# A change to a kernel

A Trainium2 kernel in raw Bass. Each change is traced through the code before it is run; then its result is given, and at the end why.

## The inputs

From the reference program:

~~~python
kernel_name = 'mk_flamingo_gated_d2_seqx_r4_f7d096'
~~~

The reference program's inputs, by name, type and shape:

~~~text
x: float32 [1, 2048, 256]
ctx_2048: float32 [1, 1601, 512]
mask_BxS2_if0: int32 [1, 1601]
mask_BxS2_ik0: int32 [1, 1601]
g_xattn: float32 [2]
g_ffn: float32 [2]
L0_xattn_W_in: float32 [256, 256]
L0_xattn_b_in: float32 [256]
L0_xattn_g_res: float32 [256]
L0_xattn_g_init: float32 [512]
L0_ffn_router_w: float32 [256, 8]
L0_ffn_router_b: float32 [8]
L0_ffn_w1: float32 [8, 256, 2048]
L0_ffn_w2: float32 [8, 1024, 256]
L1_xattn_b: float32 [1]
L1_ffn_rw1: float32 [256, 1024]
L1_ffn_rb1: float32 [1024]
L1_ffn_rw2: float32 [1024, 8]
L1_ffn_rb2: float32 [8]
L1_ffn_w1: float32 [8, 256, 1024]
L1_ffn_b1: float32 [8, 1024]
L1_ffn_w2: float32 [8, 1024, 256]
L1_ffn_b2: float32 [8, 256]
~~~

## The kernel

This version passes the check below. Parts that the changes do not touch are left out, as marked.

~~~python
from contextlib import ExitStack
import numpy as np
import concourse.bass as bass
from concourse import mybir
F32 = mybir.dt.float32
F32R = mybir.dt.float32r
I32 = mybir.dt.int32
U32 = mybir.dt.uint32
BF16 = mybir.dt.bfloat16
ALU = mybir.AluOpType
ACT = mybir.ActivationFunctionType
AX = mybir.AxisListType
P = 128
D = 256
T = 2048
NC = T // P
S2 = 1601
NK = 13
REM = S2 - 12 * P
E = 8
FF = 1024
NT0 = T // P + E - 1
NT1 = 2 * T // P + E - 1
EPS = 1e-5
MASKED = -1e30
BEYOND = -3e38
C_ID, C_L, C_L2, C_U, C_ONE = 0, 128, 256, 384, 512
# ... lines 28 to 34 stand in the diff
    a = np.exp(-dt)
    j = np.arange(P)
    gap = (j[None, :] - j[:, None]).astype(np.float64)
    c[:, C_ID:C_ID + P] = np.eye(P)
    c[:, C_L:C_L + P] = np.where(gap >= 0, np.power(a, np.maximum(gap, 0)), 0.0)
    c[:, C_L2:C_L2 + P] = np.power(a, np.minimum(gap + P, 60.0))
# ... lines 41 to 54 left out
class Chain:
    def __init__(self, sem):
        self.sem, self.n = sem, 0
    def step(self, e, made):
        self.n += 1
        made.then_inc(self.sem, 1)
        e.wait_ge(self.sem, self.n)
def build(nc, cst, x, ctx_2048, plen, kmask, g_xattn, g_ffn, W_in, b_in, g_res, g_init, rw0, rb0, w01, w02,
          att_b, rw1, rb1, rw2, rb2, w11, w12, b12, out):
    es = ExitStack()
    with es:
        def sb(name, shape, dt=F32):
            return es.enter_context(nc.sbuf_tensor(name, shape, dt))[:, :]
        def sem(name):
            return es.enter_context(nc.semaphore(name))
        X = sb("X", [P, NC * D]).rearrange("p (c d) -> p c d", d=D)
        WS = [sb(f"WS{i}", [P, 6144]) for i in range(2)]
        KS = sb("KS", [P, E * NK * P], F32R).rearrange("p (h k) -> p h k", h=E)
        V = sb("V", [P, NK * D]).rearrange("p (c d) -> p c d", d=D)
        Z0 = sb("Z0", [P, 4096])
        Z1 = sb("Z1", [P, 4096])
        QS = [sb(f"QS{i}", [P, 2048], F32R).rearrange("p (h q) -> p h q", h=4) for i in range(2)]
        AK = [sb(f"AK{i}", [P, 1024], F32R).rearrange("p (h c) -> p h c", h=8) for i in range(2)]
        AU = [sb(f"AU{i}", [P, 512], F32R).rearrange("p (h c) -> p h c", h=4) for i in range(2)]
# ... lines 79 to 93 stand in the diff
            assert at[0] <= SMN, at[0]
            return SM[:, at[0] - n:at[0]]
        ident, ones = CT[:, C_ID:C_ID + P], CT[:, C_ONE:C_ONE + P]
        gates, tg, attb, gres = sm(4), sm(4), sm(1), sm(2)
        rw0s, rb0s, rb1s, rw2s, rb2s = sm(16), sm(8), sm(8), sm(64), sm(8)
        ssk, ssv, rs, mb = sm(NK), sm(NK), sm(NK), sm(NK)
        st6, mv, rst, rst2, nh = sm(NC * 6), sm(NC * 2), sm(NC), sm(NC), sm(16)
        flag = sm(4)
# ... lines 102 to 110 stand in the diff
        hoh = sm(NK * NC).rearrange("p (j c) -> p j c", c=NC)
        LOH = Z0[:, 2304:2304 + NK * P].rearrange("p (j q) -> p j q", q=P)
        iota128 = CT[:, C_I128:C_I128 + P]
        Win = Z0[:, 0:512].rearrange("p (k n) -> p k n", k=2)
# ... lines 115 to 121 stand in the diff
        XN, XT = HIN, HT
        FXL = [Z0[:, 256 * i:256 * i + 256] for i in range(2)]
        FXT = [Z0[:, 512 + 256 * i:768 + 256 * i] for i in range(2)]
# ... lines 125 to 131 stand in the diff
        MP = [Z0[:, 3328 + 16 * i:3344 + 16 * i] for i in range(2)]
        MX = Z0[:, 3360:3364]
        RT = Z0[:, 3368:3384]
        GR0 = [WS[1][:, 2048 + 256 * i:2304 + 256 * i] for i in range(NC)]
        PT = [Z1[:, 512 * i:512 * i + 512] for i in range(8)]
        PT += [WS[0][:, 2048 + 512 * i:2560 + 512 * i] for i in range(8)]
        ACC = [WS[i][:, 0:2048] for i in range(2)]
        PIECE = 402
        XR = [Z1[:, 256 * i:256 * i + 256] for i in range(4)]
        XG = [Z1[:, 1024 + 1024 * i:2048 + 1024 * i].rearrange("p (k q) -> p k q", k=2) for i in range(2)]
        HR = [Z1[:, 3072 + 512 * i:3584 + 512 * i] for i in range(2)]
        LT = Z0[0:8, 2048:2560]
# ... lines 144 to 168 stand in the diff
        a_silu, v_h, a_h = sem("a_silu"), sem("v_h"), sem("a_h")
        v_x2, v_qn, p_q, t_q, a_q, t_pc, v_pc, v_m, t_m, a_m = (
            sem(n) for n in ("v_x2", "v_qn", "p_q", "t_q", "a_q", "t_pc", "v_pc", "v_m", "t_m", "a_m"))
        t_s, a_p, p_acc, t_v, a_ot, a_rec, t_rec, v_rt, t_ot, v_ot, v_x3 = (
# ... lines 173 to 181 stand in the diff
        def val_done(n, kc, hh):
            before = 80 * n + 4 * kc + 4 * max(0, (kc - 1) // 2)
            return before + hh + (5 if kc and kc % 2 == 0 else 1)
# ... lines 185 to 217 left out
        def _(e):
            def turned(ring, key, ins, done):
# ... lines 220 to 222 left out
                if ring["free"].get(b):
                    e.wait_ge(*ring["free"][b])
# ... lines 225 to 270 left out
            for c in range(NC + 1):
                if c < NC:
                    e.wait_ge(v_xn, c + 1)
# ... lines 274 to 276 left out
                    e.transpose(PB[4 + c % 2][:, P:2 * P], XN[c % 4][:, P:2 * P], ident).then_inc(t_xn, 1)
# ... lines 278 to 284 left out
                             stop=True).then_inc(t_lg, 1)
            def ranks(l):
                n = E * NC * (1 + l)
# ... lines 288 to 294 stand in the diff
            e.matmul(PB[4][:, 0:1], CT[0:1, C_ONE:C_ONE + P], flag[0:1, 1:2], start=True, stop=True).then_inc(t_flag, 1)
            def experts(l, nt, ring, extra):
                up_n = 2 * FF if l == 0 else FF
                def turn_x(i):
                    e.wait_ge(d_xl[l][i % 2], landed(i, 2))
                    turned(ring, ("x", l, i), [FXL[i % 2][:, k * P:k * P + P] for k in range(2)],
                           (a_tr[l], ring["n"] + 1)).then_inc(t_tr[l], 1)
                    bank_of["xt", l, i] = ring["n"]
                def up(c):
                    i, n = divmod(c, 2)
                    w = WS[i % 2][:, 0:2 * up_n].rearrange("p (k n) -> p k n", k=2)
                    if n == 0:
                        e.wait_ge(a_tr[l], bank_of["xt", l, i])
                        e.wait_ge(d_up[l][i % 2], landed(i, 2))
# ... lines 309 to 320 left out
                def down(c):
# ... lines 322 to 325 left out
                    if n == 0:
                        e.wait_ge(d_down[l][i % 2], landed(i, 2))
                        if i >= 2:
                            e.wait_ge(v_y[l], i - 1)
# ... lines 330 to 343 left out
            def keys(c):
                if c % 2 == 0 and 1 <= c // 2 <= NK:
                    k = c // 2 - 1
                    e.wait_ge(v_ka, k + 1)
                    for f in range(2):
                        t = turned(ring0, ("k", k, f), [AK[k % 2][:, 4 * f + h, :].bitcast(F32) for h in range(4)],
                                   (a_tr[0], ring0["n"] + 1))
                        t.then_inc(t_tr[0], 1)
# ... lines 352 to 401 left out
            def values(n, kc):
# ... lines 403 to 407 left out
                for hh in range(4):
                    e.matmul(PB[6][32 * hh:32 * hh + 32, :], V[:, kc, (4 * hf + hh) * 32:(4 * hf + hh) * 32 + 32],
                             PT[(g + hh) % 16], start=kc == 0, stop=kc == NK - 1,
                             tile_position=(0, 32 * hh)).then_inc(t_v, 1)
# ... lines 412 to 434 left out
            for g in range(4):
                for t4 in range(4):
                    c = 4 * g + t4
                    e.wait_ge(v_xr, c + 1)
                    turned(ring, ("xr", c), [XR[c % 4][:, k * P:k * P + P] for k in range(2)],
                           (v_xg, c + 1)).then_inc(t_xr, 1)
                for f in range(9):
                    if f < 8:
# ... lines 443 to 445 left out
                        if m == 0:
                            e.wait_ge(d_rw1, 16)
# ... lines 448 to 460 left out
                    c = 4 * g + t4
                    t = e.transpose(PB[7][:, c * E:c * E + E], LT[:, t4 * P:t4 * P + P], ident[0:8, 0:8])
# ... lines 463 to 468 stand in the diff
        def _(e):
            def stats(c):
                vc.step(e, e.bn_stats(st6[:, 6 * c:6 * c + 6], X[:, c, :]))
                e.bn_aggr(mv[:, 2 * c:2 * c + 2], st6[:, 6 * c:6 * c + 6]).then_inc(vc.sem, 1)
                vc.n += 1
            def inv_std(a=0, b=NC):
                e.wait_ge(vc.sem, vc.n)
                e.tensor_scalar(rst[:, a:b], var[:, a:b], EPS, None, ALU.add).then_inc(v_pw, 1)
            e.memset(CK[:, 12, :], 0.0).then_inc(v_pad, 1)
            e.memset(V[:, 12, :], 0.0).then_inc(v_pad, 1)
# ... lines 479 to 495 left out
            e.tensor_tensor(LOH, lo.unsqueeze(2).broadcast_to([P, NK, P]),
                            iota128.unsqueeze(1).broadcast_to([P, NK, P]), ALU.is_equal).then_inc(v_loh, 1)
# ... lines 498 to 507 left out
            e.scalar_tensor_tensor(cn[:, 15:16], CT[:, C_LAST:C_LAST + 1], wrp[:, 2:3], cn[:, 15:16],
                                   ALU.mult, ALU.add).then_inc(v_cn, 1)
# ... lines 510 to 516 left out
            e.tensor_scalar(rs, rs, 1.0 / (2 * D), EPS, ALU.mult, ALU.add).then_inc(v_pw, 1)
            e.wait_ge(p_pw, 1)
            vc.step(e, e.tensor_scalar(rs, rs, float(np.float32(np.exp(-0.001))), None, ALU.mult))
            def evac_dep(c):
                e.wait_ge(t_dep, c + 1)
                if c >= 2:
                    e.wait_ge(d_dep[c % 2], landed(c - 2, 2))
                e.tensor_tensor(DR[c % 2], PB[6 + c % 2][:, 0:D], bIB, ALU.add).then_inc(v_dep, 1)
            e.wait_ge(d_small, 192)
            for c in range(NK):
                if c >= 3:
                    e.wait_ge(t_dep, c - 1)
                e.scalar_tensor_tensor(U3[c % 3], CK[:, c, :], rs[:, c:c + 1], gIB, ALU.mult, ALU.mult).then_inc(v_u, 1)
# ... lines 530 to 539 left out
            e.tensor_scalar(rst2, rst2, EPS, None, ALU.add).then_inc(v_pw, 1)
            e.wait_ge(p_pw, 3)
            vc.step(e, e.tensor_tensor(rst2, rst2, rst, ALU.mult))
            for k in range(2):
                e.tensor_scalar(Win[:, k, :], Win[:, k, :], gres[:, k:k + 1], None, ALU.mult).then_inc(v_win, 1)
            for c in range(NC + 2):
                if c < NC:
                    if c >= 4:
                        e.wait_ge(t_hin, c - 3)
                    e.tensor_scalar(HIN[c % 4], X[:, c, :], mean[:, c:c + 1], rst2[:, c:c + 1], ALU.subtract,
                                    ALU.mult).then_inc(v_hin, 1)
                b = c - 2
                if 0 <= b < NC:
                    e.wait_ge(t_h, b + 1)
                    e.wait_ge(d_dg[b % 4], landed(b, 4))
# ... lines 555 to 557 left out
                    e.scalar_tensor_tensor(X[:, b, :], DG[b % 4], tg[:, 0:1], X[:, b, :], ALU.mult,
                                           ALU.add).then_inc(v_x1, 1)
                    e.wait_ge(v_x1, b + 1)
                    stats(b)
            def route(l, rb, nt, logits):
                picks = 1 + l
                cc = NC * picks
# ... lines 565 to 577 left out
                if picks == 1:
                    e.tensor_tensor(a3, l3, m1.unsqueeze(2).broadcast_to([P, NC, E]), ALU.subtract).then_inc(v_la[l], 1)
                    e.wait_ge(a_ex[l], 1)
                    vc.step(e, e.tensor_reduce(pr[:, 0:NC], a3, AX.X, ALU.add))
                    vc.step(e, e.reciprocal(pr[:, 0:NC], pr[:, 0:NC]))
                else:
                    vc.step(e, e.scalar_tensor_tensor(l3, oh[:, 0:NC, :], -3.0e38, l3, ALU.mult, ALU.add))
                    pick(1, m2)
                    e.tensor_tensor(tt, m2, m1, ALU.subtract).then_inc(v_la[l], 1)
                    e.wait_ge(a_ex[l], 1)
# ... lines 588 to 590 left out
                e.tensor_scalar(pr[:, 0:cc], pr[:, 0:cc], tg[:, 2 + l:3 + l], None, ALU.mult).then_inc(v_oh[l], 1)
                e.wait_ge(t_rank[l], 1)
                seg = CT[:, C_SEG:C_SEG + n] if picks == 2 else CT[:, C_SEG16:C_SEG16 + n]
                vc.step(e, e.tensor_tensor_scan(inc[:, 0:n], seg, PB[5][:, 0:n], 0.0, ALU.mult, ALU.add))
                vc.step(e, e.tensor_tensor(rk[:, 0:n], inc[:, 0:n], PB[5][:, 0:n], ALU.subtract))
                vc.step(e, e.tensor_tensor(rk[:, 0:n], rk[:, 0:n], PB[4][:, 0:n], ALU.add))
# ... lines 597 to 631 stand in the diff
            vc.step(e, e.tensor_copy(MBH[:, 0:NK], mb))
            vc.step(e, e.tensor_tensor(MBH[:, NK:2 * NK], mb, MBH[:, 0:NK].bitcast(F32), ALU.subtract))
            vc.step(e, e.tensor_copy(ssk, mski))
            e.tensor_reduce(flag[:, 0:1], ssk, AX.X, ALU.max).then_inc(v_flag, 1)
            e.wait_ge(t_flag, 1)
            e.tensor_reduce(flag[0:1, 1:2], PB[4][0:1, 0:P], AX.X, ALU.max).then_inc(v_flag, 1)
            e.wait_ge(t_flag, 2)
            e.tensor_scalar(flag[:, 2:3], PB[4][:, 0:1], 32.0 ** -0.5, None, ALU.mult).then_inc(v_flag, 1)
            e.wait_ge(v_flag, 3)
            def experts(l, nt, extra):
                def gated(c):
                    h = FS[c % 4]
                    e.wait_ge(t_up[l], 2 * c + 2)
                    e.wait_ge(a_silu, c + 1)
                    e.tensor_tensor(h, h, PB[2 * (c % 2) + 1], ALU.mult).then_inc(v_h, 1)
                def out_row(i):
                    y = PB[6 + i % 2][:, 0:D]
                    e.wait_ge(t_down[l], 2 * i + 2)
# ... lines 650 to 659 stand in the diff
                    if c >= 2 and c % 2 == 0:
                        out_row((c - 2) // 2)
                    extra(c)
            def keys(c):
                if c % 2 == 1 and c // 2 < NK:
# ... lines 665 to 669 left out
                    if k >= 2:
                        e.wait_ge(t_tr[0], bank_of["kt", k - 2, 1])
                    e.tensor_copy(a[:, :, 0:32], k3).then_inc(vc.sem, 1)
                    vc.n += 1
                    e.tensor_copy(a[:, :, 32:64], k3)
                    for j, o in ((0, 96), (1, 98)):
                        e.tensor_copy(a[:, :, o:o + 1], MBH[:, j * NK + k:j * NK + k + 1].bitcast(F32)
                                      .unsqueeze(1).broadcast_to([P, E, 1]))
                    e.wait_ge(vc.sem, vc.n)
# ... lines 679 to 686 stand in the diff
                e.tensor_scalar(rst2[:, a:b], rst[:, a:b], flag[:, 2:3], None, ALU.mult).then_inc(v_qn, 1)
            def split(j):
# ... lines 689 to 695 left out
                e.tensor_tensor(au[:, :, 99:100], MX.unsqueeze(2), au[:, :, 97:98].bitcast(F32),
                                ALU.subtract).then_inc(v_m, 1)
# ... lines 698 to 721 left out
            def into_x(n, part):
# ... lines 723 to 727 left out
                elif part == 1:
                    e.wait_ge(t_ot, n + 1)
                    e.wait_ge(v_rt, n + 1)
                    e.tensor_tensor(OT.rearrange("p (g d) -> p g d", d=32),
                                    PB[bank_of["o", n]].rearrange("p (g d) -> p g d", d=32),
                                    RT.unsqueeze(2).broadcast_to([P, 16, 32]), ALU.mult).then_inc(v_ot, 1)
                elif part == 2:
                    e.wait_ge(v_ot, n + 1)
                    e.scalar_tensor_tensor(v, OT.rearrange("p (c d) -> p c d", c=4), tg[:, 1:2], v, ALU.mult,
                                           ALU.add).then_inc(v_x3, 1)
                elif part >= 4 and hf:
                    e.wait_ge(v_x3, n + 1)
# ... lines 740 to 750 left out
            e.wait_ge(t_v, 640)
            for g in range(4):
                for t4 in range(4):
# ... lines 754 to 759 stand in the diff
                    if g >= 2:
                        e.wait_ge(t_hr, 8 * (g - 2) + 8)
                    e.tensor_copy(XG[g % 2][:, :, t4 * P:t4 * P + P],
                                  PB[bank_of["xr", c]][:, 0:D].rearrange("p (k q) -> p k q", k=2)).then_inc(v_xg, 1)
                e.wait_ge(t_lm, 8 * g + 8)
                if g:
                    e.wait_ge(t_lt, g)
# ... lines 767 to 786 stand in the diff
            e.dma_start(CK[:, 0:12, :], ctx_2048[0:12 * P, 0:D].rearrange("(c p) d -> p c d", p=P)).then_inc(d_ctx, 16)
            e.wait_ge(v_pad, 2)
            e.dma_start(CK[0:REM, 12, :], ctx_2048[12 * P:S2, 0:D]).then_inc(d_ctx, 16)
            e.dma_start(V[:, 0:12, :], ctx_2048[0:12 * P, D:2 * D].rearrange("(c p) d -> p c d", p=P)).then_inc(d_ctx, 16)
            e.dma_start(V[0:REM, 12, :], ctx_2048[12 * P:S2, D:2 * D]).then_inc(d_ctx, 16)
# ... lines 792 to 802 stand in the diff
                e.activation(PB[4][:, 0:D], CK[:, c, :], ACT.Square, accum_out=ssk[:, c:c + 1]).then_inc(a_ss, 1)
                e.activation(PB[5][:, 0:D], V[:, c, :], ACT.Square, accum_out=ssv[:, c:c + 1]).then_inc(a_ss, 1)
                e.wait_ge(a_ss, 2 * c + 2)
            for c in range(NC):
# ... lines 807 to 809 left out
                e.activation(HT[c % 4], PB[4 + c % 2][:, 0:D], ACT.Copy).then_inc(a_ht, 1)
            for c in range(NC):
                e.wait_ge(t_xn, c + 1)
                if c >= 4:
                    e.wait_ge(t_lg, c - 3)
                e.activation(XT[c % 4], PB[4 + c % 2][:, 0:D], ACT.Copy).then_inc(a_xt, 1)
            e.wait_ge(v_la[0], 1)
            e.activation(la, la, ACT.Exp).then_inc(a_ex[0], 1)
            def experts(l, nt, extra):
                def turn_x(i):
                    e.wait_ge(t_tr[l], bank_of["xt", l, i])
                    if i >= 2:
                        e.wait_ge(t_up[l], (2 - l) * 2 * (i - 1))
                    e.activation(FXT[i % 2], PB[bank_of["x", l, i]][:, 0:D], ACT.Copy).then_inc(a_tr[l], 1)
                def gated(c):
                    i, n = divmod(c, 2)
                    e.wait_ge(t_up[l], 2 * c + 1 if l == 0 else c + 1)
                    if c >= 4:
                        e.wait_ge(t_down[l], c - 3)
                    if l == 0:
                        e.activation(FS[c % 4], PB[2 * (c % 2)], ACT.Silu).then_inc(a_silu, 1)
                    else:
                        for j in range(4):
                            o = 2 * FF + 4 * n + j
                            t = e.activation(FS[c % 4][:, j * P:j * P + P], PB[c % 4][:, j * P:j * P + P], ACT.Silu,
                                             bias=WS[i % 2][:, o:o + 1])
                        t.then_inc(a_h, 1)
                turn_x(0)
                for c in range(2 * nt + 1):
                    if c < 2 * nt:
                        gated(c)
                    if c % 2 == 0 and c // 2 + 1 < nt:
                        turn_x(c // 2 + 1)
                    extra(c)
            def keys(c):
                if c % 2 == 0 and 1 <= c // 2 <= NK:
                    k = c // 2 - 1
                    for f in range(2):
                        e.wait_ge(t_tr[0], bank_of["kt", k, f])
# ... lines 849 to 877 left out
            def scores(n, kc, hh):
                g = 52 * n + 4 * kc + hh
                e.wait_ge(t_s, g + 1)
                if g >= 16:
                    m, rest = divmod(g - 16, 52)
                    k, h = divmod(rest, 4)
                    e.wait_ge(t_v, val_done(m, k, h))
# ... lines 885 to 887 left out
            def attended(n):
                e.wait_ge(t_v, 80 * n + 80)
                if n:
                    e.wait_ge(v_x3, n)
# ... lines 892 to 902 left out
            e.wait_ge(v_la[1], 1)
            e.activation(tt, tt, ACT.Exp).then_inc(a_ex[1], 1)
            experts(1, NT1, lambda c: None)
        @block.gpsimd
        def _(e):
            e.memset(zero, 0.0).then_inc(p_set, 1)
# ... lines 909 to 927 left out
            e.wait_ge(d_dep[0], landed(NK - 1, 2))
            e.wait_ge(d_dep[1], landed(NK - 2, 2))
            for c in range(NC):
                if c >= 4:
                    e.wait_ge(v_x1, c - 3)
# ... lines 933 to 951 stand in the diff
                c = 4 * qg + t4
                a, qt = AK[j % 2], QT[j % 2]
                q3 = qt.rearrange("p (h d) -> p h d", h=4)
                e.wait_ge(v_qn, 2 if qg else 1)
                if j < 2:
                    e.wait_ge(t_tr[0], bank_of["kt", NK - 1, 1])
                    for o, v in ((96, 1.0), (97, 0.0), (98, 1.0), (99, 0.0)):
                        e.memset(a[:, 0:4, o:o + 1].bitcast(F32), v)
                else:
                    e.wait_ge(t_q, j - 1)
                pc.step(e, e.tensor_scalar(qt, X[:, c, hf * P:hf * P + P], mean[:, c:c + 1], rst2[:, c:c + 1],
                                           ALU.subtract, ALU.mult))
# ... lines 964 to 976 stand in the diff
                for t4 in range(4):
                    for i in range(16):
                        if n == 1 and t4 == 2 and i == 5:
                            power(rst[:, 4:NC], 6)
                        if i == (12 if n == 1 and t4 == 2 else 6) and 4 * n + t4 + 2 < 32:
                            queries(4 * n + t4 + 2)
                        yield
            def scores(n, kc, hh):
# ... lines 985 to 989 left out
                if kc == 1:
                    if n >= 2:
                        e.wait_ge(t_v, 80 * (n - 1))
                    e.tensor_tensor(acc, PT[(g - 4) % 16], PT[g % 16], ALU.add).then_inc(p_acc, 1)
                else:
                    e.wait_ge(p_acc, acc_done(n, kc - 2, hh))
# ... lines 996 to 1019 stand in the diff
            for c in range(0, NC, 4):
                e.dma_start(X[:, c:c + 4, :], x[c * P:(c + 4) * P, :].rearrange("(c p) d -> p c d", p=P)).then_inc(d_x, 16)
            e.dma_start(gIB, g_init[:, 0:D].partition_broadcast(P)).then_inc(d_small, 16)
            e.dma_start(bIB, b_in.partition_broadcast(P)).then_inc(d_small, 16)
            e.dma_start(Win, W_in.rearrange("(k p) n -> p k n", p=P)).then_inc(d_small, 16)
            e.dma_start(gres, g_res).then_inc(d_small, 16)
            e.dma_start(gates[:, 0:2], g_xattn.partition_broadcast(P)).then_inc(d_small, 16)
            e.dma_start(gates[:, 2:4], g_ffn.partition_broadcast(P)).then_inc(d_small, 16)
            e.dma_start(attb, att_b.partition_broadcast(P)).then_inc(d_small, 16)
            e.dma_start(rw0s.rearrange("p (k n) -> p k n", k=2), rw0.rearrange("(k p) n -> p k n", p=P)).then_inc(d_small, 16)
            e.dma_start(rb0s, rb0.partition_broadcast(P)).then_inc(d_small, 16)
            e.dma_start(rb1s, rb1).then_inc(d_small, 16)
            e.dma_start(rw2s.rearrange("p (k n) -> p k n", k=8), rw2.rearrange("(k p) n -> p k n", p=P)).then_inc(d_small, 16)
            e.dma_start(rb2s, rb2.partition_broadcast(P)).then_inc(d_small, 16)
# ... lines 1034 to 1095 stand in the diff
    import concourse.bacc as bacc
    from concourse.bass_utils import run_bass_kernel_spmd
    def arr(a, *shape):
        return np.ascontiguousarray(np.asarray(a).reshape(shape))
# ... lines 1100 to 1107 left out
    ins = {
# ... lines 1109 to 1130 left out
        "w12": blocks(L1_ffn_w2, 8),
        "b12": arr(L1_ffn_b2, E, D),
    }
    nc = bacc.Bacc("TRN2", target_bir_lowering=False, num_devices=1)
    args, arrays = {}, {}
# ... lines 1136 to 1142 stand in the diff
~~~

## The check

Each version is built for the chip and then run in the instruction-level simulator with its race detector on. The run must end, and the outputs must be finite and agree with the reference within bounds. A version can fail by a data race, a semaphore race, a deadlock, NaN or inf, wrong values, a read of memory that it has not written, or a refusal by the build. The simulator fills memory that was never written with NaN and refuses most reads of bytes that still belong to an earlier tile.

## Change 1, to the kernel above

~~~diff
--- before.py
+++ after.py
@@ -28,7 +28,7 @@
 C_SEG, C_IO8, C_IOT, C_TP, C_SEG16 = 640, 896, 904, 944, 960
 C_PAD, C_LAST, C_UI, C_I128 = 1088, 1089, 1090, 1218
 C_N = 1346
-SMN = 2960
+SMN = 3080
 def constants():
     c = np.zeros((P, C_N), np.float32)
     dt = -np.log(-np.expm1(-0.001))
@@ -79,15 +79,15 @@
         MBH = sb("MBH", [P, 2 * NK], F32R)
         CT = sb("CT", [P, C_N])
         SM = sb("SM", [P, SMN])
-        SI = sb("SI", [P, 128], I32)
+        SI = sb("SI", [P, 168], I32)
         CK = Z1[:, 0:NK * D].rearrange("p (c d) -> p c d", d=D)
         PQ = es.enter_context(nc.psum_tensor("PQ", [P, 2048], F32))[:, :]
         PB = [PQ[:, 512 * i:512 * i + 512] for i in range(4)]
         PB += [es.enter_context(nc.psum_tensor(f"PB{i}", [P, 512], F32))[:, :] for i in range(4, 8)]
         def scratch(name, rows):
             return nc.dram_tensor(name, [rows, D], F32, kind="Internal").ap()
-        dep_d, xs0, ys0, xs1, ys1 = (scratch(n, r) for n, r in (
-            ("dep_d", NK * P), ("xs0", NT0 * P), ("ys0", NT0 * P), ("xs1", NT1 * P), ("ys1", NT1 * P)))
+        dep_d, xn0, xn1, yd = (scratch(n, r) for n, r in (
+            ("dep_d", NK * P), ("xn0", T + 1), ("xn1", T + 1), ("yd", T + 1)))
         at = [0]
         def sm(n):
             at[0] += n
@@ -102,9 +102,12 @@
         lg, la, OH = sm(NC * E), sm(NC * E), sm(2 * NC * E)
         inc, rk = sm(2 * NC * E), sm(2 * NC * E)
         m1, m2, pr, tt, pos = sm(NC), sm(NC), sm(2 * NC), sm(NC), sm(2 * NC)
-        cnt, nti, bi, bas = sm(E), sm(E), sm(E), sm(E)
-        mxx, sc7 = sm(80), sm(280)
+        nti, bi, bas, far = sm(E), sm(E), sm(E), sm(E)
+        tile, lane, tabp = sm(2 * NC), sm(2 * NC), sm(40)
+        mxx, sc7 = sm(40), sm(280)
+        VW = V.rearrange("p c d -> p (c d)")
         plugi, posi, eidi, ntii, mski = SI[:, 0:16], SI[:, 16:48], SI[:, 48:88], SI[:, 88:96], SI[:, 96:109]
+        tabi = SI[:, 128:168]
         leni, poi, poh = SI[:, 109:122], SI[:, 56:69], SI[:, 69:82]
         lenf, vv, hi, lo = sm(NK), sm(NK), sm(NK), sm(NK)
         hst, cn, wrp = sm(NC), sm(NC), sm(4)
@@ -115,7 +118,7 @@
         gIB, bIB = Z0[:, 512:768], Z0[:, 768:1024]
         U3 = [Z0[:, 1024 + 256 * i:1280 + 256 * i] for i in range(3)]
         DR = [Z0[:, 1792 + 256 * i:2048 + 256 * i] for i in range(2)]
-        zero = WS[1][:, 3072:5120]
+        zero = Z1[0:1, 3584:3840]
         HIN = [WS[1][:, 256 * i:256 * i + 256] for i in range(4)]
         HT = [WS[1][:, 1024 + 256 * i:1280 + 256 * i] for i in range(4)]
         DG = [WS[1][:, 2048 + 256 * i:2304 + 256 * i] for i in range(4)]
@@ -125,7 +128,6 @@
         FS = [Z0[:, 1024 + 512 * i:1536 + 512 * i] for i in range(4)]
         FY = [Z0[:, 3072 + 256 * i:3328 + 256 * i] for i in range(2)]
         FB = [Z0[:, 3584 + 256 * i:3840 + 256 * i] for i in range(2)]
-        GR = [Z1[:, 256 * i:256 * i + 256] for i in range(8)]
         RW1 = Z0[:, 0:2048].rearrange("p (k n) -> p k n", k=2)
         QT = [Z0[:, 2048 + 128 * i:2176 + 128 * i] for i in range(2)]
         REC, OT = Z0[:, 2304:2816], Z0[:, 2816:3328]
@@ -144,25 +146,25 @@
         mean = mv.rearrange("p (c s) -> p c s", s=2)[:, :, 0]
         var = mv.rearrange("p (c s) -> p c s", s=2)[:, :, 1]
         d_plen, d_x, d_cst, d_ctx, d_small = (sem(n) for n in ("d_plen", "d_x", "d_cst", "d_ctx", "d_small"))
-        d_clear = [sem("d_clear0"), sem("d_clear1")]
+        d_zero = [sem("d_zero0"), sem("d_zero1")]
         d_dep = [sem(f"d_dep{i}") for i in range(2)]
         d_dg = [sem(f"d_dg{i}") for i in range(4)]
-        d_sc = [[sem(f"d_sc{l}{i}") for i in range(4)] for l in range(2)]
+        d_xn = [[sem(f"d_xn{l}{i}") for i in range(4)] for l in range(2)]
         d_up = [[sem(f"d_up{l}{i}") for i in range(2)] for l in range(2)]
         d_down = [[sem(f"d_down{l}{i}") for i in range(2)] for l in range(2)]
         d_bias = [sem(f"d_bias{i}") for i in range(2)]
         d_xl = [[sem(f"d_xl{l}{i}") for i in range(2)] for l in range(2)]
         d_y = [[sem(f"d_y{l}{i}") for i in range(2)] for l in range(2)]
-        d_gr = [[sem(f"d_gr{l}{i}") for i in range((NC, 8)[l])] for l in range(2)]
-        d_rw1, d_out = sem("d_rw1"), sem("d_out")
+        d_yd = [sem(f"d_yd{g}") for g in range(4)]
+        d_rw1, d_res = sem("d_rw1"), sem("d_res")
         v_pad, p_set, a_tg = sem("v_pad"), sem("p_set"), sem("a_tg")
         v_len, t_plg, v_loh, v_hst, v_cn, v_plug = (sem(n) for n in ("v_len", "t_plg", "v_loh", "v_hst", "v_cn", "v_plug"))
         a_ss, v_pw, p_pw = sem("a_ss"), sem("v_pw"), sem("p_pw")
         v_u, t_dep, v_dep, v_win = sem("v_u"), sem("t_dep"), sem("v_dep"), sem("v_win")
         v_hin, t_hin, a_ht, t_h, v_x1 = sem("v_hin"), sem("t_hin"), sem("a_ht"), sem("t_h"), sem("v_x1")
         v_xn, t_xn, a_xt, t_lg = sem("v_xn"), sem("t_xn"), sem("a_xt"), sem("t_lg")
-        v_la, a_ex, v_oh, t_rank, v_pos, v_eid, v_xs = (
-            [sem(f"{n}{l}") for l in range(2)] for n in ("v_la", "a_ex", "v_oh", "t_rank", "v_pos", "v_eid", "v_xs"))
+        v_la, a_ex, v_oh, t_rank, v_slot, t_tab, v_tab, v_eid = (
+            [sem(f"{n}{l}") for l in range(2)] for n in ("v_la", "a_ex", "v_oh", "t_rank", "v_slot", "t_tab", "v_tab", "v_eid"))
         v_flag, t_flag, v_mbh, v_ka, t_ka = (sem(n) for n in ("v_flag", "t_flag", "v_mbh", "v_ka", "t_ka"))
         t_tr, a_tr, t_up, t_down, v_y = (
             [sem(f"{n}{l}") for l in range(2)] for n in ("t_tr", "a_tr", "t_up", "t_down", "v_y"))
@@ -173,9 +175,14 @@
             sem(n) for n in ("t_s", "a_p", "p_acc", "t_v", "a_ot", "a_rec", "t_rec", "v_rt", "t_ot", "v_ot", "v_x3"))
         t_xr, v_xr, v_xg, t_hr, a_hr, t_lm, v_lt, t_lt = (
             sem(n) for n in ("t_xr", "v_xr", "v_xg", "t_hr", "a_hr", "t_lm", "v_lt", "t_lt"))
-        v_x4 = sem("v_x4")
         vc = Chain(sem("v_own"))
         pc = Chain(sem("p_own"))
+        def slot_table(l):
+            nt, cc = (NT0, NT1)[l], NC * (1 + l)
+            lanes = WS[1][:, 4096 - cc * P:4096].rearrange("p (q n) -> p q n", n=P)
+            hot = WS[1][:, 4096:4096 + cc * nt].rearrange("p (q t) -> p q t", t=nt)
+            vals = (WS[1][:, 4608:4608 + 2 * cc * nt] if l == 0 else VW[:, 0:2 * cc * nt])
+            return lanes, hot, vals.rearrange("p (q s t) -> p q s t", s=2, t=nt)
         bank_of = {}
         def landed(i, slots):
             return 16 * (i // slots + 1)
@@ -288,7 +295,17 @@
                 e.wait_ge(v_oh[l], 1)
                 e.matmul(PB[4][:, 0:n], CT[:, C_U:C_U + P], OH[:, 0:n], start=True, stop=True)
                 e.matmul(PB[5][:, 0:n], ones, OH[:, 0:n], start=True, stop=True).then_inc(t_rank[l], 1)
+            def tables(l):
+                nt, cc = (NT0, NT1)[l], NC * (1 + l)
+                lanes, _, vals = slot_table(l)
+                for q in range(cc):
+                    if q % 8 == 0:
+                        e.wait_ge(v_slot[l], q // 8 + 1)
+                    t = e.matmul(PB[6][:, 0:2 * nt], lanes[:, q, :], vals[:, q, :, :].rearrange("p s t -> p (s t)"),
+                                 start=q == 0, stop=q == cc - 1)
+                t.then_inc(t_tab[l], 1)
             ranks(0)
+            tables(0)
             e.wait_ge(v_flag, 1)
             e.matmul(PB[4][0:1, 0:P], flag[:, 0:1], ident, start=True, stop=True).then_inc(t_flag, 1)
             e.wait_ge(v_flag, 2)
@@ -463,6 +480,7 @@
                 t.then_inc(t_lt, 1)
             e.wait_ge(v_xg, NC)
             ranks(1)
+            tables(1)
             ring1 = {"banks": (4, 5), "n": 0, "free": {}}
             experts(1, NT1, ring1, lambda c: None)
         @block.vector
@@ -597,35 +615,52 @@
                 last = inc[:, 0:n].rearrange("p (e c) -> p e c", e=E)[:, :, cc - 1]
                 vc.step(e, e.tensor_scalar(ntii, last, float(P - 1), None, ALU.add))
                 vc.step(e, e.tensor_single_scalar(ntii, ntii, 7, ALU.arith_shift_right))
-                vc.step(e, e.tensor_scalar(nti, ntii, 1.0, None, ALU.max))
+                vc.step(e, e.tensor_scalar(nti, ntii, 1.0, -1.0, ALU.max, ALU.add))
                 vc.step(e, e.tensor_tensor_scan(bi, ones[:, 0:E], nti, 0.0, ALU.mult, ALU.add))
                 vc.step(e, e.tensor_tensor(bas, bi, nti, ALU.subtract))
-                vc.step(e, e.tensor_scalar(bas, bas, float(P), None, ALU.mult))
+                vc.step(e, e.tensor_scalar(bas, bas, float(P), float(7 * P), ALU.mult, ALU.add))
+                vc.step(e, e.scalar_tensor_tensor(far, CT[:, C_IO8:C_IO8 + E], float(P), bas, ALU.mult, ALU.subtract))
                 r3 = rk[:, 0:n].rearrange("p (e c) -> p e c", e=E)
+                i3 = inc[:, 0:n].rearrange("p (e c) -> p e c", e=E)
+                vc.step(e, e.scalar_tensor_tensor(i3, r3, float(P), far.unsqueeze(2).broadcast_to([P, E, cc]), ALU.is_lt,
+                                                  ALU.mult))
                 vc.step(e, e.tensor_tensor(r3, r3, bas.unsqueeze(2).broadcast_to([P, E, cc]), ALU.add))
+                vc.step(e, e.tensor_tensor(rk[:, 0:n], rk[:, 0:n], inc[:, 0:n], ALU.add))
                 vc.step(e, e.tensor_tensor(rk[:, 0:n], rk[:, 0:n], OH[:, 0:n], ALU.mult))
                 vc.step(e, e.tensor_reduce(pos[:, 0:cc], rk[:, 0:n].rearrange("p (e c) -> p c e", e=E), AX.X, ALU.add))
-                e.tensor_copy(posi[:, 0:cc], pos[:, 0:cc]).then_inc(v_pos[l], 1)
-                b7 = sc7[:, 0:nt * 7].rearrange("p (t e) -> p t e", e=7)
-                vc.step(e, e.tensor_tensor(b7, CT[:, C_IOT:C_IOT + nt].unsqueeze(2).broadcast_to([P, nt, 7]),
-                                           bi[:, 0:7].unsqueeze(1).broadcast_to([P, nt, 7]), ALU.is_ge))
-                vc.step(e, e.tensor_reduce(mxx[:, 0:nt], b7, AX.X, ALU.add))
-                e.tensor_copy(eidi[:, 0:nt], mxx[:, 0:nt]).then_inc(v_eid[l], 1)
+                vc.step(e, e.tensor_copy(posi[:, 0:cc], pos[:, 0:cc]))
+                vc.step(e, e.tensor_single_scalar(posi[:, 0:cc], posi[:, 0:cc], 7, ALU.arith_shift_right))
+                vc.step(e, e.tensor_copy(tile[:, 0:cc], posi[:, 0:cc]))
+                vc.step(e, e.scalar_tensor_tensor(lane[:, 0:cc], tile[:, 0:cc], -float(P), pos[:, 0:cc], ALU.mult, ALU.add))
+                lanes, hot, vals = slot_table(l)
+                vc.step(e, e.tensor_tensor(hot, CT[:, C_IOT:C_IOT + nt].unsqueeze(1).broadcast_to([P, cc, nt]),
+                                           tile[:, 0:cc].unsqueeze(2).broadcast_to([P, cc, nt]), ALU.is_equal))
+                for k in range(picks):
+                    e.tensor_tensor(vals[:, k * NC:(k + 1) * NC, 0, :], hot[:, k * NC:(k + 1) * NC, :],
+                                    CT[:, C_TP:C_TP + NC].unsqueeze(2).broadcast_to([P, NC, nt]), ALU.mult)
+                e.tensor_tensor(vals[:, :, 1, :], hot, pr[:, 0:cc].unsqueeze(2).broadcast_to([P, cc, nt]), ALU.mult)
+                for q in range(0, cc, 8):
+                    e.tensor_tensor(lanes[:, q:q + 8, :], iota128.unsqueeze(1).broadcast_to([P, 8, P]),
+                                    lane[:, q:q + 8].unsqueeze(2).broadcast_to([P, 8, P]), ALU.is_equal).then_inc(v_slot[l], 1)
+                nd = nt - E
+                b7 = sc7[:, 0:nd * 7].rearrange("p (t e) -> p t e", e=7)
+                vc.step(e, e.tensor_tensor(b7, CT[:, C_IOT:C_IOT + nd].unsqueeze(2).broadcast_to([P, nd, 7]),
+                                           bi[:, 0:7].unsqueeze(1).broadcast_to([P, nd, 7]), ALU.is_ge))
+                vc.step(e, e.tensor_reduce(mxx[:, 0:nd], b7, AX.X, ALU.add))
+                e.tensor_copy(eidi[:, E:nt], mxx[:, 0:nd]).then_inc(v_eid[l], 1)
+                e.wait_ge(t_tab[l], 1)
+                e.tensor_copy(tabi[:, 0:nt], PB[6][:, 0:nt]).then_inc(v_tab[l], 1)
+                e.tensor_copy(tabp[:, 0:nt], PB[6][:, nt:2 * nt]).then_inc(v_tab[l], 1)
             inv_std()
             e.wait_ge(p_pw, 4)
             for c in range(NC):
                 if c >= 4:
                     e.wait_ge(t_xn, c - 3)
+                    e.wait_ge(d_xn[0][c % 4], landed(c - 4, 4))
                 e.tensor_scalar(XN[c % 4], X[:, c, :], mean[:, c:c + 1], rst[:, c:c + 1], ALU.subtract,
                                 ALU.mult).then_inc(v_xn, 1)
             e.wait_ge(t_lg, NC)
             route(0, rb0s, NT0, PB[6][:, 0:NC * E].rearrange("p (c e) -> p c e", e=E))
-            e.wait_ge(t_xn, NC)
-            for c in range(NC):
-                if c >= 4:
-                    e.wait_ge(d_sc[0][c % 4], landed(c - 4, 4))
-                e.tensor_scalar(XN[c % 4], X[:, c, :], mean[:, c:c + 1], rst[:, c:c + 1], ALU.subtract,
-                                ALU.mult).then_inc(v_xs[0], 1)
             vc.step(e, e.tensor_scalar(mb[:, 0:NK], mski, -MASKED, MASKED, ALU.mult, ALU.add))
             vc.step(e, e.tensor_scalar(mb[:, 0:NK], mb[:, 0:NK], attb[:, 0:1], None, ALU.add))
             vc.step(e, e.tensor_tensor(mb[:, 12:13], mb[:, 12:13], CT[:, C_PAD:C_PAD + 1], ALU.add))
@@ -650,10 +685,11 @@
                     if i >= 2:
                         e.wait_ge(d_y[l][i % 2], landed(i - 2, 2))
                     if l == 0:
-                        e.tensor_copy(FY[i % 2], y).then_inc(v_y[l], 1)
+                        e.tensor_scalar(FY[i % 2], y, tabp[:, i:i + 1], None, ALU.mult).then_inc(v_y[l], 1)
                     else:
                         e.wait_ge(d_bias[i % 2], landed(i, 2))
-                        e.tensor_tensor(FY[i % 2], y, FB[i % 2], ALU.add).then_inc(v_y[l], 1)
+                        vc.step(e, e.tensor_tensor(FY[i % 2], y, FB[i % 2], ALU.add))
+                        e.tensor_scalar(FY[i % 2], FY[i % 2], tabp[:, i:i + 1], None, ALU.mult).then_inc(v_y[l], 1)
                 for c in range(2 * nt + 1):
                     if c < 2 * nt and l == 0:
                         gated(c)
@@ -679,8 +715,8 @@
                     e.tensor_tensor(a[:, :, 64:96], k3, a[:, :, 0:32].bitcast(F32), ALU.subtract).then_inc(v_ka, 1)
             experts(0, NT0, keys)
             def added(c):
-                e.wait_ge(d_gr[0][c], 16)
-                e.scalar_tensor_tensor(X[:, c, :], GR0[c], pr[:, c:c + 1], X[:, c, :], ALU.mult, ALU.add).then_inc(v_x2, 1)
+                e.wait_ge(d_yd[c // 4], 16)
+                e.tensor_tensor(X[:, c, :], X[:, c, :], GR0[c], ALU.add).then_inc(v_x2, 1)
                 e.wait_ge(v_x2, c + 1)
                 stats(c)
             def query_norms(a, b):
@@ -754,6 +790,7 @@
                     c = 4 * g + t4
                     if c >= 4:
                         e.wait_ge(t_xr, c - 3)
+                        e.wait_ge(d_xn[1][c % 4], landed(c - 4, 4))
                     e.tensor_scalar(XR[c % 4], X[:, c, :], mean[:, c:c + 1], rst[:, c:c + 1], ALU.subtract,
                                     ALU.mult).then_inc(v_xr, 1)
                     e.wait_ge(t_xr, c + 1)
@@ -767,20 +804,7 @@
                 e.tensor_copy(LT, PB[6][0:8, :]).then_inc(v_lt, 1)
             e.wait_ge(t_lt, 4)
             route(1, rb2s, NT1, PB[7][:, 0:NC * E].rearrange("p (c e) -> p c e", e=E))
-            e.wait_ge(t_xr, NC)
-            for c in range(NC):
-                if c >= 4:
-                    e.wait_ge(d_sc[1][c % 4], 2 * landed(c - 4, 4))
-                e.tensor_scalar(XR[c % 4], X[:, c, :], mean[:, c:c + 1], rst[:, c:c + 1], ALU.subtract,
-                                ALU.mult).then_inc(v_xs[1], 1)
             experts(1, NT1, lambda c: None)
-            for c in range(NC):
-                for k in range(2):
-                    s = (2 * c + k) % 8
-                    e.wait_ge(d_gr[1][s], landed(c, 4))
-                    e.scalar_tensor_tensor(X[:, c, :], GR[s], pr[:, k * NC + c:k * NC + c + 1], X[:, c, :], ALU.mult,
-                                           ALU.add).then_inc(v_x4, 1)
-                    e.wait_ge(v_x4, 2 * c + k + 1)
         @block.scalar
         def _(e):
             e.dma_start(CT, cst).then_inc(d_cst, 16)
@@ -792,11 +816,8 @@
             e.dma_start(mski, kmask).then_inc(d_ctx, 16)
             e.wait_ge(d_small, 192)
             e.wait_ge(p_set, 1)
-            for i, buf, nt in ((0, xs0, NT0), (1, xs1, NT1)):
-                v = buf.rearrange("(p r) d -> p (r d)", p=P)
-                for r in range(0, nt, 8):
-                    k = min(8, nt - r)
-                    e.dma_start(v[:, r * D:(r + k) * D], zero[:, 0:k * D]).then_inc(d_clear[i], 16)
+            for l, buf in ((0, xn0), (1, xn1)):
+                e.dma_start(buf[0:1, :], zero).then_inc(d_zero[l], 16)
             e.activation(tg, gates, ACT.Tanh).then_inc(a_tg, 1)
             e.wait_ge(d_ctx, 80)
             for c in range(NK):
@@ -933,19 +954,29 @@
                 e.indirect_dma_start(DG[c % 4], None, dep_d, bass.IndirectOffsetOnAxis(
                     ap=plugi[:, c:c + 1].bitcast(U32), axis=0)).then_inc(d_dg[c % 4], 16)
             power(rst, 4)
-            e.wait_ge(v_pos[0], 1)
-            e.wait_ge(d_clear[0], 48)
-            for c in range(NC):
-                e.wait_ge(v_xs[0], c + 1)
-                e.indirect_dma_start(xs0, bass.IndirectOffsetOnAxis(ap=posi[:, c:c + 1].bitcast(U32), axis=0),
-                                     XN[c % 4], None).then_inc(d_sc[0][c % 4], 16)
-            def fetched(g):
-                for c in range(4 * g, 4 * g + 4):
-                    e.indirect_dma_start(GR0[c], None, ys0, bass.IndirectOffsetOnAxis(
-                        ap=posi[:, c:c + 1].bitcast(U32), axis=0)).then_inc(d_gr[0][c], 16)
-            e.wait_ge(d_y[0][0], landed(NT0 - 1, 2))
-            e.wait_ge(d_y[0][1], landed(NT0 - 2, 2))
-            e.wait_ge(v_y[0], NT0)
+            def experts(l, nt, xn, into, **add):
+                def fetch(i):
+                    if i >= 2:
+                        e.wait_ge(t_tr[l], bank_of["xt", l, i - 2])
+                    e.indirect_dma_start(FXL[i % 2], None, xn, bass.IndirectOffsetOnAxis(
+                        ap=tabi[:, i:i + 1].bitcast(U32), axis=0)).then_inc(d_xl[l][i % 2], 16)
+                def give(i):
+                    e.wait_ge(v_y[l], i + 1)
+                    if i:
+                        e.wait_ge(d_y[l][(i - 1) % 2], landed(i - 1, 2))
+                    e.indirect_dma_start(into, bass.IndirectOffsetOnAxis(ap=tabi[:, i:i + 1].bitcast(U32), axis=0),
+                                         FY[i % 2], None, **add).then_inc(d_y[l][i % 2], 16)
+                e.wait_ge(v_tab[l], 2)
+                e.wait_ge(d_zero[l], 16)
+                for i in range(4):
+                    e.wait_ge(d_xn[l][i], landed(NC - 1, 4))
+                fetch(0)
+                fetch(1)
+                for i in range(nt):
+                    if i + 2 < nt:
+                        fetch(i + 2)
+                    give(i)
+            experts(0, NT0, xn0, yd)
             def queries(j):
                 n, t4 = divmod(j, 4)
                 qg, hf = divmod(n, 2)
@@ -964,13 +995,8 @@
                 e.tensor_copy(a[:, 0:4, 64:96], q3)
                 pc.step(e, e.tensor_copy(a[:, 0:4, 0:32], q3))
                 e.tensor_tensor(a[:, 0:4, 32:64], q3, a[:, 0:4, 0:32].bitcast(F32), ALU.subtract).then_inc(p_q, 1)
-            fetched(0)
             power(rst[:, 0:4], 5)
-            queries(0)
-            queries(1)
-            for g in range(1, 4):
-                fetched(g)
-            for j in range(2, 6):
+            for j in range(6):
                 queries(j)
             def maxima(n):
                 yield
@@ -996,24 +1022,10 @@
                     e.tensor_tensor(acc, acc, PT[g % 16], ALU.add).then_inc(p_acc, 1)
             interleaved(maxima, scores, lambda *a: None, lambda n: None, lambda n: None, lambda n, part: None)
             power(rst, 7)
-            e.wait_ge(v_pos[1], 1)
-            e.wait_ge(d_clear[1], 80)
-            for c in range(NC):
-                e.wait_ge(v_xs[1], c + 1)
-                for k in range(2):
-                    j = k * NC + c
-                    e.indirect_dma_start(xs1, bass.IndirectOffsetOnAxis(ap=posi[:, j:j + 1].bitcast(U32), axis=0),
-                                         XR[c % 4], None).then_inc(d_sc[1][c % 4], 16)
-            e.wait_ge(d_y[1][0], landed(NT1 - 1, 2))
-            e.wait_ge(d_y[1][1], landed(NT1 - 2, 2))
-            for c in range(NC):
-                if c >= 4:
-                    e.wait_ge(v_x4, 2 * (c - 4) + 2)
-                for k in range(2):
-                    s = (2 * c + k) % 8
-                    j = k * NC + c
-                    e.indirect_dma_start(GR[s], None, ys1, bass.IndirectOffsetOnAxis(
-                        ap=posi[:, j:j + 1].bitcast(U32), axis=0)).then_inc(d_gr[1][s], 16)
+            e.wait_ge(d_res, 64)
+            experts(1, NT1, xn1, out, compute_op=ALU.add)
+            for i in range(2):
+                e.wait_ge(d_y[1][i], landed(NT1 - 1 - (NT1 - 1 - i) % 2, 2))
         @block.sync
         def _(e):
             e.dma_start(leni, plen).then_inc(d_plen, 16)
@@ -1034,62 +1046,73 @@
             for c in range(NK):
                 e.wait_ge(v_dep, c + 1)
                 e.dma_start(dep_d[c * P:(c + 1) * P, :], DR[c % 2]).then_inc(d_dep[c % 2], 16)
-            def experts(l, nt, xs, ys, w_up, w_down):
+            def experts(l, nt, w_up, w_down, free):
                 up_n = 4 * FF if l == 0 else 2 * FF + 8
                 regs = {}
+                def row(i, n):
+                    return bass.ds(regs[i] * n, n) if i >= E else slice(i * n, i * n + n)
                 def load_up(i):
                     if i >= 2:
                         e.wait_ge(t_up[l], (2 - l) * 2 * (i - 1))
                         if l == 1:
                             e.wait_ge(a_h, 2 * (i - 1))
-                    regs[i] = e.value_load(eidi[0:1, i:i + 1], min_val=0, max_val=E - 1)
-                    e.dma_start(WS[i % 2][:, 0:up_n], w_up[bass.ds(regs[i] * P, P), :]).then_inc(d_up[l][i % 2], 16)
+                    if i >= E:
+                        if i == E:
+                            e.wait_ge(v_eid[l], 1)
+                        regs[i] = e.value_load(eidi[0:1, i:i + 1], min_val=0, max_val=E - 1)
+                    e.dma_start(WS[i % 2][:, 0:up_n], w_up[row(i, P), :]).then_inc(d_up[l][i % 2], 16)
                 def load_down(i):
                     if i >= 2:
                         e.wait_ge(t_down[l], 2 * (i - 2) + 2)
-                    e.dma_start(WS[i % 2][:, 4096:6144], w_down[bass.ds(regs[i] * P, P), :]).then_inc(d_down[l][i % 2], 16)
+                    e.dma_start(WS[i % 2][:, 4096:6144], w_down[row(i, P), :]).then_inc(d_down[l][i % 2], 16)
                     if l == 1:
                         if i >= 2:
                             e.wait_ge(v_y[l], i - 1)
-                        e.dma_start(FB[i % 2], b12[bass.ds(regs[i], 1), :].partition_broadcast(P)
-                                    ).then_inc(d_bias[i % 2], 16)
-                def load_x(i):
-                    if i >= 2:
-                        e.wait_ge(t_tr[l], bank_of["xt", l, i - 2])
-                    e.dma_start(FXL[i % 2], xs[i * P:(i + 1) * P, :]).then_inc(d_xl[l][i % 2], 16)
+                        e.dma_start(FB[i % 2], b12[row(i, 1), :].partition_broadcast(P)).then_inc(d_bias[i % 2], 16)
                 for i in range(2):
-                    load_x(i)
+                    free(i)
                     load_up(i)
                     load_down(i)
-                load_x(2)
                 for c in range(1, 2 * nt + 1):
                     i = c // 2
                     if c % 2:
                         if i + 2 < nt:
                             load_up(i + 2)
-                        if i + 3 < nt:
-                            load_x(i + 3)
-                    else:
-                        if i + 1 < nt:
-                            load_down(i + 1)
-                        e.wait_ge(v_y[l], i)
-                        e.dma_start(ys[(i - 1) * P:i * P, :], FY[(i - 1) % 2]).then_inc(d_y[l][(i - 1) % 2], 16)
-            e.wait_ge(v_eid[0], 1)
-            for i in range(4):
-                e.wait_ge(d_sc[0][i], 64)
-            e.wait_ge(d_clear[0], 48)
-            e.wait_ge(d_clear[1], 80)
-            experts(0, NT0, xs0, ys0, w01, w02)
+                    elif i + 1 < nt:
+                        load_down(i + 1)
+            for c in range(NC):
+                e.wait_ge(v_xn, c + 1)
+                e.dma_start(xn0[1 + c * P:1 + (c + 1) * P, :], XN[c % 4]).then_inc(d_xn[0][c % 4], 16)
+            def free0(i):
+                if i == 1:
+                    e.wait_ge(t_tab[0], 1)
+                    for k in range(4):
+                        e.wait_ge(d_xn[0][k], landed(NC - 1, 4))
+            experts(0, NT0, w01, w02, free0)
+            for i in range(2):
+                e.wait_ge(d_y[0][i], landed(NT0 - 1 - (NT0 - 1 - i) % 2, 2))
+            for g in range(4):
+                e.dma_start(WS[1][:, 2048 + 1024 * g:3072 + 1024 * g].rearrange("p (c d) -> p c d", d=D),
+                            yd[1 + 512 * g:513 + 512 * g, :].rearrange("(c p) d -> p c d", p=P)).then_inc(d_yd[g], 16)
             e.wait_ge(t_down[0], 2 * NT0)
             e.dma_start(RW1, rw1.rearrange("(k p) n -> p k n", p=P)).then_inc(d_rw1, 16)
-            e.wait_ge(v_eid[1], 1)
-            for i in range(4):
-                e.wait_ge(d_sc[1][i], 128)
-            experts(1, NT1, xs1, ys1, w11, w12)
-            for c in range(NC):
-                e.wait_ge(v_x4, 2 * c + 2)
-                e.dma_start(out[c * P:(c + 1) * P, :], X[:, c, :]).then_inc(d_out, 16)
-            e.wait_ge(d_out, 16 * NC)
+            for g in range(4):
+                e.wait_ge(v_x3, 2 * g + 2)
+                e.dma_start(out[1 + 512 * g:513 + 512 * g, :].rearrange("(c p) d -> p c d", p=P),
+                            X[:, 4 * g:4 * g + 4, :]).then_inc(d_res, 16)
+            e.wait_ge(t_v, 640)
+            def stored():
+                for c in range(NC):
+                    e.wait_ge(v_xr, c + 1)
+                    e.dma_start(xn1[1 + c * P:1 + (c + 1) * P, :], XR[c % 4]).then_inc(d_xn[1][c % 4], 16)
+            def free1(i):
+                if i == 1:
+                    stored()
+                    e.wait_ge(t_tab[1], 1)
+            experts(1, NT1, w11, w12, free1)
+            e.wait_ge(d_res, 64)
+            for i in range(2):
+                e.wait_ge(d_y[1][i], landed(NT1 - 1 - (NT1 - 1 - i) % 2, 2))
 def kernel(x, ctx_2048, mask_BxS2_if0, mask_BxS2_ik0, g_xattn, g_ffn, L0_xattn_W_in, L0_xattn_b_in, L0_xattn_g_res,
            L0_xattn_g_init, L0_ffn_router_w, L0_ffn_router_b, L0_ffn_w1, L0_ffn_w2, L1_xattn_b, L1_ffn_rw1,
            L1_ffn_rb1, L1_ffn_rw2, L1_ffn_rb2, L1_ffn_w1, L1_ffn_b1, L1_ffn_w2, L1_ffn_b2):
@@ -1136,7 +1159,7 @@
     for name, a in ins.items():
         arrays["in_" + name] = a
         args[name] = nc.dram_tensor("in_" + name, a.shape, mybir.dt.from_np(a.dtype), kind="ExternalInput").ap()
-    out = nc.dram_tensor("out_0", (T, D), F32, kind="ExternalOutput").ap()
+    out = nc.dram_tensor("out_0", (T + 1, D), F32, kind="ExternalOutput").ap()
     build(nc, out=out, **args)
     r = run_bass_kernel_spmd(nc, [arrays], core_ids=[0])
-    return np.asarray(r.results[0]["out_0"]).reshape(1, T, D)
+    return np.ascontiguousarray(np.asarray(r.results[0]["out_0"])[1:].reshape(1, T, D))
~~~

### Trace

1. The hunks in order.
 - SMN goes from 2960 to 3080, and SI from 128 to 168 columns.
 - Scratch becomes `dep_d, xn0, xn1, yd`, the last three with T+1 rows. xs/ys go.
 - `far`, `tile`, `lane`, `tabp`, `VW` and `tabi` appear; `cnt` goes and `mxx` shrinks.
 - `zero` moves from WS[1] to `Z1[0:1, 3584:3840]`. `GR` goes.
 - d_clear, d_sc, d_gr, v_pos, v_xs and v_x4 give way to d_zero, d_xn, d_yd, d_res, v_slot, t_tab and v_tab.
 - TensorE gets `tables(l)` into PB[6].
 - VectorE builds slots, lanes and values, and scales FY by `tabp`.
 - ScalarE stores the zero row twice instead of clearing xs.
 - GpSimd gathers FXL and scatters FY, at l=1 adding into `out`.
 - Sync loads the first eight experts without eidi, stores XN, XR and X, and reads yd back.
 - out gets T+1 rows and the host drops row 0.

2. Space, since the total is near the limit. Bytes per partition: X 16384, WS 49152, KS 53248, V 13312, Z0 and Z1 32768, QS 16384, AK 8192, AU 4096, MBH 104, CT 5384, SM 12320, SI 672. The sum is 212016 against about 212,800 usable, so about 800 bytes remain. The new small tiles add 64 + 40 - 40 = 64 columns against 120 granted.

3. Slot arithmetic. `nti` is max(tiles,1)-1, `bi` its running sum, and `bas` becomes 128 times the exclusive sum plus 896. Rank 5 of expert 3 takes `far` = 384 - bas, giving 389, which is tile 3, lane 5. Rank 130 with exclusive sum 2 gives 256+896+130 = 1282, which is tile 10 = 8+2. This matches the eids written at `eidi[:, E:nt]`. Extra tiles are at most 15 (l=0) and 31 (l=1), equal to nt-8. `inc` is overwritten only after `last` has been used. The values behind C_TP lie in left-out lines; the row must be token+1, and nothing printed contradicts it.

4. Does the table's space overlap something live? At l=0 lanes are WS[1][2048:4096], hot 4096:4464, vals 4608:5344. XN holds 0:1024 and XT 1024:2048. At l=1 lanes are 0:4096, hot 4096:5344, and vals V[0:2496] of 3328 columns. VectorE has passed `e.wait_ge(t_v, 640)`, so V, PT and ACC have been read. WS[1] is reloaded only after `e.wait_ge(t_tab[0], 1)` or `e.wait_ge(t_tab[1], 1)`.

5. PB[6] holds the table, then receives y of tile 0. Could down(0) overwrite it before the VectorE copies? TensorE needs d_xl first, whose gather follows `e.wait_ge(v_tab[l], 2)`, and both copies raise v_tab. Ordered.

6. Stores of XN and XR. Sync waits v_xn c+1, then stores. VectorE at c=4 waits d_xn[0][0] ≥ 16, at c=9 slot 1 ≥ 32, at c=15 slot 3 ≥ 48. GpSimd waits 64 on all four before it gathers. For l=1, sync reaches `stored()` after load_up(0) and load_down(0), which have no waits at i=0; no cycle.

7. FY. `give(i)` waits v_y i+1 and the previous scatter, so scatters run one at a time. This meets the Trainium skill's DMA page, which says accumulates on the same bytes must wait for each other. Sync waits d_y[0][0] = 192 and d_y[0][1] = 176, then reads yd. VectorE waits d_yd before OT and MX reuse FY's columns. GpSimd's removed d_y waits are replaced through v_qn, which follows all d_yd.

8. The accumulation base. Sync stores out[1:] after v_x3 2g+2, and GpSimd waits `e.wait_ge(d_res, 64)`. Row 0 of out has no writer before the adds. At l=1 there are 39*128 = 4992 slots for 4096 picks, so 896 empty slots add 0 into row 0. If the simulator fills that output row with NaN, the add reads NaN there. The host discards the row, so no returned value is affected. Whether the simulator objects to the read is open, and it happens late, in the second expert layer. By the DMA page a row repeated in one DMA keeps one writer's data on trn2, with accumulate-add the initial value plus exactly one addend, and indices must be unique within one DMA; no printed line uses row 0 afterwards.

9. The moved `zero`. ScalarE issues `e.dma_start(buf[0:1, :], zero).then_inc(d_zero[l], 16)` for l=0 and then l=1. Both read Z1 partition 0, columns 3584:3840. CK ends at 3328, so the early phases leave it alone. Next owner: PT[7] = Z1[:, 3584:4096], written by ScalarE's softmax when g%16 = 7, first at g=7. Later HR[1] covers it too.

10. Which wait says that both reads have ended before PT[7] is written? GpSimd's experts(0) waits `d_zero[0]` only. `d_zero[1]` is waited solely by GpSimd's experts(1), after all the attention. The names are new, so no untouched left-out line can wait on them. Before the change sync waited `d_clear[0], 48` and `d_clear[1], 80` ahead of all expert loads; both waits were removed, and sync has no replacement.

11. Can something else order it? ScalarE issued the second DMA in its own program order, but issuing is not completion. The d_zero[0] wait concerns the earlier DMA of that queue, so even a first-in-first-out queue would not cover the later one. The DMA page says completion is not FIFO per issuing engine. No later DMA of ScalarE is visible whose completion would stand in. The read of `zero` for xn1 therefore has no happens-before edge to PT[7]. In time the gap is long, so values would come out right, but the detector judges order.

12. Weighing. The new-name chains for XN, tables, FY and out are closed by waits. The unordered pair is zero read (d_zero[1]) against the exp write of PT[7] in the first attention block. It is present on every schedule and is met before the out row 0 question. The forecast is a data race on Z1[0:1, 3584:3840]; the second possibility is the unwritten row 0 of out.

Verdict before the run: it fails with a data race (chance of passing: 27 in 100).

### Result

The version failed with a data race.

~~~text
RaceCondition: Single-core race (core 0)
WRITE(Z1) without proper synchronization with prior op READ(Z1) that updates d_zero1 to 16, but this WRITE only waited on d_zero1 >= 0. The prior op is SDMA packets on HWDGE queue of Activation (qActDynamicHW) engines 0 (#7 on engine 0).
Prior Instruction I-9224 : ACT DMACopy out=[dt.float32@xn1_set:[[256, 1], [1, 256]]] in=[dt.float32@Z1_set+3584:[[4096, 1], [1, 256]]] queue=qActDynamicHW mode=Copy oob_is_err=True cce_op=AluOpType.bypass single_packet=False ant_dge_precooked=True  update:S[d_zero1]+=16
Current Instruction I-9644 : ACT Activation wait:S[t_s]>=8 out=[dt.float32@Z1_set+3584:[[4096, 128], [1, 512]]] in=[dt.float32@PQ_set+512:[[2048, 128], [1, 512]], 0, 1, 0] func=ActivationFunctionType.Exp  update:S[a_p]++1
~~~

## Why change 1 failed

Another version passed the same check. Against the failing version (the hunks that bear on the fault; 8 others are left out):

~~~diff
--- before.py
+++ after.py
@@ -118,7 +118,7 @@
         gIB, bIB = Z0[:, 512:768], Z0[:, 768:1024]
         U3 = [Z0[:, 1024 + 256 * i:1280 + 256 * i] for i in range(3)]
         DR = [Z0[:, 1792 + 256 * i:2048 + 256 * i] for i in range(2)]
-        zero = Z1[0:1, 3584:3840]
+        zero = Z1[:, 3584:3840]
         HIN = [WS[1][:, 256 * i:256 * i + 256] for i in range(4)]
         HT = [WS[1][:, 1024 + 256 * i:1280 + 256 * i] for i in range(4)]
         DG = [WS[1][:, 2048 + 256 * i:2304 + 256 * i] for i in range(4)]
@@ -817,7 +820,7 @@
             e.wait_ge(d_small, 192)
             e.wait_ge(p_set, 1)
             for l, buf in ((0, xn0), (1, xn1)):
-                e.dma_start(buf[0:1, :], zero).then_inc(d_zero[l], 16)
+                e.dma_start(buf[0:P, :], zero).then_inc(d_zero[l], 16)
             e.activation(tg, gates, ACT.Tanh).then_inc(a_tg, 1)
             e.wait_ge(d_ctx, 80)
             for c in range(NK):
@@ -967,7 +970,8 @@
                     e.indirect_dma_start(into, bass.IndirectOffsetOnAxis(ap=tabi[:, i:i + 1].bitcast(U32), axis=0),
                                          FY[i % 2], None, **add).then_inc(d_y[l][i % 2], 16)
                 e.wait_ge(v_tab[l], 2)
-                e.wait_ge(d_zero[l], 16)
+                for z in d_zero:
+                    e.wait_ge(z, 16)
                 for i in range(4):
                     e.wait_ge(d_xn[l][i], landed(NC - 1, 4))
                 fetch(0)
~~~

ScalarE issues `e.dma_start(buf[0:1, :], zero).then_inc(d_zero[l], 16)` twice; the l=1 copy is I-9224, reading Z1 columns 3584:3840 of partition 0. The change moved `zero` there, and `PT[7]` is `Z1[:, 3584:4096]`, written by the Exp I-9644 (`S[t_s]>=8`, so g=7). That write knows only `d_zero1 >= 0`: in attention's past only `d_zero[0]` was waited for, since `experts(0)` has `e.wait_ge(d_zero[l], 16)`.

In the passing kernel `zero` lay in `WS[1][:, 3072:5120]`, and sync waited `d_clear[0]` 48 and `d_clear[1]` 80 before any expert load; the change removed those waits.

The rule is the DMA page's: the full semaphore count shows that the copy is done, and the count waited for here, that of `d_zero[0]`, is the earlier DMA's. The message applies it.

The repair's `for z in d_zero:` makes GpSimd wait for both counts before the first gather; the path through yd, `v_qn` and `t_s` carries this to the Exp. That is a cure.

A chip lacks the order too. The code confines damage, though: `xn1` row 0 feeds only empty slots, whose result is scaled by 0 and added to dropped row 0 (assuming the left-out C_TP values are token+1). A wrong result on a chip is not run and unlikely.

The trace in hindsight. Steps 9 to 11 decided it: the new owner, the missing `d_zero[1]` wait, and completion not following issue. One clause of step 7 is false: `v_qn` does not follow all `d_yd` at its first count. In the passing kernel `queries(0)`, which waits for `v_qn` 1, came before the fetches of chunks 4 to 15, so that count can follow only the first four chunks, now `d_yd[0]`. The step's conclusion stands, because sync waits for both `d_y` counts before it issues any read of yd. The other steps on ordering hold.

Recounted: 212016 bytes used and about 800 left; 192 and 176 for d_y; 4992 - 4096 = 896 empty slots.

Step 9's first write at g=7 rested partly on left-out softmax lines; the message's `S[t_s]>=8` confirms it. Step 3 rested on the left-out C_TP values.

Step 8's second doubt, accumulation onto the unwritten row of `out`, is not settled by this run, which stopped at the race first.

To carry over. When a change moves a DMA's source buffer and renames its semaphores, check that each such DMA, including the one for a later layer, is waited for before the buffer's next owner writes; a wait for an earlier DMA on the same queue does not cover it.
